# Graph attention and graph convolution layers by Strassen-Winograd block products

A Trainium2 kernel in Tile, and a series of changes to it. Each change is traced through the code, then its result is given.

The kernel normalises and transposes the node features, projects queries and values, adds the product of queries and features to twice the transposed adjacency and exponentiates it, then attends over the values and runs a normalised graph convolution. Most large products of `graph_layers_kernel` are split into seven block products (`p1` to `p7`, or `m1` and `p2` to `p7` in `Chain`), whose operands are blocks or sums and differences of blocks; `Chain` defers the end of each product group, `rest`, into the next group. Most SBUF tiles come from `arena`, one buffer per tag (`large`, `mid`, `half`, `quarter`), and PSUM tiles from eight bank tags, so successive stages take turns on the same slots. `nc.tensor` multiplies, `nc.vector` adds, `nc.scalar` exponentiates, `nc.sync` mostly loads and `nc.gpsimd` mostly stores. Tracked reads, writes and slot releases order them, and in the score loop `in_order` also records the traced order of the engines it is given.

## The inputs

The reference program's inputs, by name, type and shape:

~~~text
x: float32 [3327, 512]
adj: float32 [3327, 3327]
L0_gnn_Wq: float32 [512, 512]
L0_gnn_bq: float32 [512]
L0_gnn_Wk: float32 [512, 512]
L0_gnn_bk: float32 [512]
L0_gnn_Wv: float32 [512, 512]
L0_gnn_bv: float32 [512]
L1_gnn_W: float32 [512, 512]
~~~

## The kernel

This version passes the check below. Parts that the changes do not touch are left out, as marked.

~~~python
import itertools
import math
from contextlib import ExitStack, contextmanager
import concourse.bass as bass
import concourse.tile as tile
from concourse import mybir
from concourse.masks import make_identity
from concourse._compat import with_exitstack
F32 = mybir.dt.float32
AF = mybir.ActivationFunctionType
ALU = mybir.AluOpType
AX = mybir.AxisListType
P = 128
BW = 512
EPS = 1e-5
LOWEST = -3.4028234e38
SMALL, LARGE, RATIO = 1e-20, 1e20, 1024.0
ORDER = ("p5", "p1", "p6", "p7", "p2", "p3", "p4")
B_OF = {"p1": "B11", "p2": "B21", "p3": "B22", "p4": "T4", "p5": "T1", "p6": "T2", "p7": "T3"}
A_OF = {"p1": "A11", "p2": "A12", "p3": "S4", "p4": "A22", "p5": "S1", "p6": "S2", "p7": "S3"}
SUMS = ("S3", "S1", "S2", "S4")
HALF = 13
PAIRS = 6
STRIPS = (0, 14)
HT = (7, 6)
H = tuple(n * P for n in HT)
Q = tuple(n * P // 2 for n in HT)
@with_exitstack
def graph_layers_kernel(
    ctx: ExitStack,
    tc: tile.TileContext,
    x: bass.AP,
# ... lines 33 to 41 left out
):
    nc = tc.nc
    N = out.shape[0]
    NP, D = x.shape
    DC = D // P
    NT = NP // P
    scale = 1.0 / math.sqrt(D)
    E = D // 2
    def pieces(n):
        m = n - n % 16
        return [(0, m), (m, n)] if m and m < n else [(0, n)]
    def store(dst, src, n):
        for a, z in pieces(n):
            nc.gpsimd.dma_start(dst[a:z], src[a:z])
    arena = ctx.enter_context(tc.tile_pool(name="arena", bufs=1))
    banks = ctx.enter_context(tc.tile_pool(name="banks", bufs=1, space=bass.MemoryType.PSUM))
    def large(k, shape, name):
        return arena.tile(shape, F32, name=name, tag=f"large{k}")
    def mid(k, shape, name):
        return arena.tile(shape, F32, name=name, tag=f"mid{k}")
    def half(k, shape, name):
        return arena.tile(shape, F32, name=name, tag=f"half{k}")
    def quarter(k, shape, name):
        return arena.tile(shape, F32, name=name, tag=f"quarter{k}")
    def bank(k, name):
        return banks.tile([P, BW], F32, name=name, tag=f"bank{k}")
    def ring(*slots):
        turn = itertools.cycle(slots)
        def take(shape, name):
            kind, k = next(turn)
            return kind(k, shape, name)
        return take
    @contextmanager
    def in_order(*engines):
        traced = nc.cur_bb.bb.instructions
        before = traced[-1]
        yield
        begin = next(k for k in reversed(range(len(traced))) if traced[k] is before) + 1
        last = {}
        for ins in traced[begin:]:
            if ins.engine in engines:
                if ins.engine in last:
                    tc.add_manual_dep(ins, last[ins.engine].name,
                                      mybir.DependencyInfo(mybir.DependencyClass.NoSync, mybir.DependencyReason.DATA),
                                      reason="in_order")
                last[ins.engine] = ins
    const = ctx.enter_context(tc.tile_pool(name="const", bufs=1))
    dram = ctx.enter_context(tc.tile_pool(name="dram", bufs=1, space=bass.MemoryType.DRAM))
    small = ctx.enter_context(tc.tile_pool(name="small", bufs=4))
    ident = const.tile([P, P], F32, name="ident")
    make_identity(nc, ident)
    mhalf = const.tile([P, 1], F32, name="mhalf")
    nc.vector.memset(mhalf, -0.5)
    ones = const.tile([P, 1], F32, name="ones")
    nc.vector.memset(ones, 1.0)
    pad = const.tile([P, 1], F32, name="pad")
    nc.vector.memset(pad, 0.0)
    if N < NP:
        nc.gpsimd.affine_select(pad, pad, pattern=[[0, 1]], compare_op=ALU.is_gt, fill=-1000.0,
                                base=N - (NT - 1) * P, channel_multiplier=-1)
    padding = const.tile([P, 1], F32, name="padding")
    nc.vector.tensor_scalar(padding, pad, -1e-3, None, op0=ALU.mult)
    bq_sb = const.tile([P, DC], F32, name="bq_sb")
    nc.sync.dma_start(bq_sb, bq)
    tot = const.tile([P, NT], F32, name="tot")
    qd = dram.tile([P, DC, NP], F32, name="qd")
    vd = [dram.tile([P, 4, E], F32, name=f"vd{t}") for t in range(HALF)]
    pd = [[dram.tile([P, 4, H[s]], F32, name=f"p{s}_{t}") for t in range(HALF)] for s in range(2)]
    sumd = [[dram.tile([P, len(SUMS), H[s]], F32, name=f"sum{s}_{t}") for t in range(HALF)] for s in range(2)]
    x1d = [dram.tile([P, D], F32, name=f"x1d{i}") for i in range(NT)]
    rowd = [[dram.tile([P, D], F32, name=f"row{g}_{i}") for i in range(NT)] for g in range(2)]
    t2d = [[dram.tile([P, 4, P], F32, name=f"t2{g}_{t}") for t in range(PAIRS + 1)] for g in range(2)]
    def four_sums(o, g):
        nc.vector.tensor_add(o[:, 0:2], g[:, 0:4:3], g[:, 1:2].to_broadcast([P, 2, g.shape[-1]]))
        nc.vector.tensor_add(o[:, 2], o[:, 1], g[:, 0])
        nc.vector.tensor_add(o[:, 3], o[:, 2], g[:, 2])
    def four_differences(b):
        yield nc.vector.tensor_sub(b[4], b[0], b[1])
        yield nc.vector.tensor_add(b[5], b[3], b[4])
        yield nc.vector.tensor_sub(b[6], b[1], b[3])
        yield nc.vector.tensor_sub(b[7], b[2], b[5])
    def diagonal(a, r0, c0):
        lo, hi = max(r0, c0), min(r0 + P, c0 + a.shape[-1])
        return (slice(lo - c0, hi - c0), ident[:, lo - r0 : hi - r0]) if lo < hi else None
    def norm(src):
        st = small.tile([P, 6], F32, name="st")
        nc.vector.bn_stats(st, src)
        mv = small.tile([P, 2], F32, name="mv")
        nc.vector.bn_aggr(mv, st)
        ve = small.tile([P, 1], F32, name="ve")
        nc.vector.tensor_scalar(ve, mv[:, 1:2], EPS, None, op0=ALU.add)
        rstd = small.tile([P, 1], F32, name="rstd")
        nc.gpsimd.tensor_tensor(rstd, ve, mhalf, op=ALU.pow)
        nb = small.tile([P, 1], F32, name="nb")
        nc.vector.scalar_tensor_tensor(nb, mv[:, 0:1], -1.0, rstd, op0=ALU.mult, op1=ALU.mult)
        return rstd, nb
    PACKS = ((0, 3), (3, 3), (6, 3), (9, 4))
    A = {"m1": 0, "p2": 1, "p4": 2, "p5": 3, "p6": 4, "p7": 5, "p3": 6}
    B = {"m1": 0, "p2": 2, "p3": 3, "p5": 4, "p6": 5, "p7": 6, "p4": 7}
    hp = [large(k, [P, 7, 2, n * P], f"hp{k}") for k, (_, n) in enumerate(PACKS)]
    def h_of(t, product, c):
        k = next(k for k, (a, n) in enumerate(PACKS) if a <= t < a + n)
        o = (t - PACKS[k][0]) * P
        return hp[k][:, A[product], c, o : o + P]
    def psum_ring(*ks):
        turn = itertools.cycle(ks)
        return lambda name: bank(next(turn), name)
    x_bank, y_bank, z_bank, tp_bank = psum_ring(0, 1), psum_ring(2, 3), psum_ring(4, 5), psum_ring(6, 7)
    class Chain:
        before = None
        def __init__(self, product, first, more, last):
            X, Y, Z = x_bank("X"), y_bank("Y"), z_bank("Z")
            product(Y, "m1", True)
            first(0, Y, -1)
            product(Z, "p5", True)
            first(3, Z, -1)
            product(X, "p2", True)
            more(0, X)
            product(Y, "p6", False)
            first(1, Y, -1)
            Chain.finish()
            product(Z, "p3", False)
            more(1, Z)
            product(Y, "p7", False)
            more(3, Y)
            def rest():
                product(Y, "p4", False)
                first(2, Y, 1)
                last()
            Chain.before = rest
        @staticmethod
        def finish():
            if Chain.before:
                Chain.before()
            Chain.before = None
    x_ring = ring(*((mid, k) for k in (0, 1, 2, 5)))
    v_ring = ring(*((mid, k) for k in (9, 10, 11, 12, 3, 6, 7, 8)))
    def load_x(i, queue=nc.sync):
        xt = x_ring([P, D], "xt")
        queue.dma_start(xt, x[i * P : (i + 1) * P])
        return xt
    order = [(k, t + y * HALF) for k, (a, n) in enumerate(PACKS) for t in range(a, a + n) for y in range(2)]
    first = {i: load_x(i, nc.scalar) for _, i in order[:4]}
    def blocks(slots, name):
        return [b[:, k] for b in (half(j, [P, 2, 2, E], name) for j in slots) for k in range(2)]
    w_q, w_k = ([half(k, [P, 2, D], name) for k in slots] for name, slots in (("wq", (0, 1)), ("wk", (2, 3))))
    for c in range(DC):
        for w, src in ((w_q, wq), (w_k, wk)):
            nc.sync.dma_start(w[c // 2][:, c % 2], src[c * P : (c + 1) * P])
    bv_sb = quarter(0, [P, D], "bv_sb")
    nc.sync.dma_start(bv_sb, bass.AP(tensor=bv.tensor, offset=bv.offset, ap=[[0, P], [1, D]]))
    w_v = blocks(range(8, 12), "wv")
    for c in range(DC):
        for z in range(2):
            nc.sync.dma_start(w_v[2 * (c // 2) + z][:, c % 2], wvT[c * P : (c + 1) * P, z * E : (z + 1) * E])
    M = blocks(range(4, 8), "M")
    u = const.tile([P, DC], F32, name="u")
    ps = [bank(k, "mm") for k in range(DC)]
    for c in range(DC):
        for r in range(DC):
            nc.tensor.matmul(ps[r], w_q[c // 2][:, c % 2, r * P : (r + 1) * P], w_k[c // 2][:, c % 2],
                             start=c == 0, stop=c == DC - 1)
    for r in range(DC):
# ... lines 205 to 207 left out
    for r in range(DC):
        for c in range(DC):
            nc.tensor.matmul(pu[:, r : r + 1], w_k[c // 2][:, c % 2, r * P : (r + 1) * P], bq_sb[:, c : c + 1],
                             start=c == 0, stop=c == DC - 1)
    nc.vector.tensor_scalar(u, pu[:, :DC], scale, None, op0=ALU.mult)
    for b in (M, w_v):
        for _ in four_differences(b):
            pass
        nc.scalar.mul(b[0], b[0], -1.0)
    def h_transposed(k):
        a, n = PACKS[k]
        for _, i in (o for o in order if o[0] == k):
            xt = first.pop(i) if i in first else load_x(i)
            rstd, nb = norm(xt)
            nc.scalar.activation(xt, xt, AF.Relu, bias=nb, scale=rstd)
            pt = tp_bank("tp").rearrange("p (c e) -> p c e", c=DC)
            for c in range(DC):
                nc.tensor.transpose(pt[:, c], xt[:, c * P : (c + 1) * P], ident)
            w = slice((i % HALF - a) * P, (i % HALF - a + 1) * P)
            if i < HALF:
                nc.scalar.copy(hp[k][:, 0:2, :, w], pt.rearrange("p (a c) e -> p a c e", a=2))
            else:
                nc.scalar.copy(hp[k][:, 2, :, w], pt[:, 2:4])
                nc.vector.tensor_add(hp[k][:, 3, :, w], hp[k][:, 2, :, w], pt[:, 0:2])
                nc.vector.tensor_add(hp[k][:, 5, :, w], hp[k][:, 0, :, w], pt[:, 0:2])
        nc.vector.tensor_add(hp[k][:, 4], hp[k][:, 3], hp[k][:, 0])
        nc.vector.tensor_add(hp[k][:, 6], hp[k][:, 1], hp[k][:, 4])
    def project_q(k):
        a, n = PACKS[k]
        w = n * P
        qs = [half(12 + j, [P, 2, BW], "qs") for j in range(4)]
        def chain(o):
            def product(ps, name, start):
                for c in range(2):
                    nc.tensor.matmul(ps[:, :w], M[B[name]][:, c, o * P : (o + 1) * P], hp[k][:, A[name], c],
                                     start=start and c == 0, stop=c == 1, skip_group_check=True)
            def first(j, ps, sign):
                d = 2 * (j % 2) + o
                nc.scalar.activation(qs[j][:, o, :w], ps[:, :w], AF.Identity, bias=u[:, d : d + 1], scale=float(sign))
            def more(j, ps):
                nc.vector.tensor_add(qs[j][:, o, :w], qs[j][:, o, :w], ps[:, :w])
            def last():
                if o == 1:
                    for j in range(4):
                        y, z = divmod(j, 2)
                        i = (y * HALF + a) * P
                        nc.gpsimd.dma_start(qd[:, 2 * z : 2 * z + 2, i : i + w], qs[j][:, :, :w])
            Chain(product, first, more, last)
        for o in range(2):
            chain(o)
    def project_v(k):
        a, n = PACKS[k]
        def chain(t0, m):
            vs = [v_ring([P, 2, E], "vs")[:, :m] for _ in range(4)]
            def product(ps, name, start):
                for j in range(m):
                    for c in range(2):
                        nc.tensor.matmul(ps[:, j * E : (j + 1) * E], h_of(t0 + j, name, c), w_v[B[name]][:, c],
                                         start=start and c == 0 and j == 0, stop=c == 1, skip_group_check=True)
            def of(ps):
                return ps[:, : m * E].rearrange("p (j e) -> p j e", j=m)
            def first(j, ps, sign):
                z = j % 2
                bias = bv_sb[:, z * E : (z + 1) * E].unsqueeze(1).to_broadcast([P, m, E])
                (nc.vector.tensor_add if sign > 0 else nc.vector.tensor_sub)(vs[j], bias, of(ps))
            def more(j, ps):
                nc.vector.tensor_add(vs[j], vs[j], of(ps))
            def last():
                for j in range(m):
                    for y in range(4):
                        nc.gpsimd.dma_start(vd[t0 + j][:, y], vs[y][:, j])
            Chain(product, first, more, last)
        for t0 in range(a, a + n, 2):
            chain(t0, min(2, a + n - t0))
    h_transposed(0)
    for k in range(len(PACKS)):
        if k + 1 < len(PACKS):
            h_transposed(k + 1)
        project_q(k)
        project_v(k)
    groups = [(s, q) for s in range(2) for q in range(2)]
    g_rings = ring(*((mid, k) for k in range(4))), ring(*((mid, k) for k in range(4, 9)))
    o_ring = ring(*((mid, k) for k in range(9, 13)))
    q_slots = ((0, 1, 2, 3, 4, 5, 6, 7), (8, 9, 10, 11, 12, 13, 14, 15))
    def queries(n):
        s, q = groups[n]
        wd = Q[s]
        qt = [half(k, [P, 2, Q[0]], "qt")[:, :, :wd] for k in q_slots[n % 2][:4]]
        for k in range(2):
            for y in range(2):
                c = STRIPS[s] * P + y * H[s] + q * wd
                nc.sync.dma_start(qt[2 * k + y], qd[:, 2 * k : 2 * k + 2, c : c + wd])
        return qt
    def more_queries(n, qt):
        wd = Q[groups[n][0]]
        qt += [half(k, [P, 2, Q[0]], "qt")[:, :, :wd] for k in q_slots[n % 2][4:]]
        for _ in four_differences(qt):
            yield
        nc.scalar.mul(qt[0], qt[0], -1.0)
        yield
    def adjacency(s, q, t):
        wd, c = Q[s], q * Q[s]
        g = [take([P, 2, Q[0]], f"g{k}")[:, :, :wd] for k, take in enumerate(g_rings)]
        for k in range(2):
            r0, c0 = (k * HALF + t) * P, STRIPS[s] * P
            src = adjT[r0 : r0 + P, c0 : c0 + 2 * H[s]].rearrange("p (y w) -> p y w", y=2)
            nc.sync.dma_start(g[k], src[:, :, c : c + wd])
        return g
    def outer_sums(s, q, t, g):
        wd, c = Q[s], q * Q[s]
        pair = [o_ring([P, 2, Q[0]], "o")[:, :, :wd] for _ in range(2)]
        o = [pair[m // 2][:, m % 2] for m in range(4)]
        of = ((g[0][:, 0], g[0][:, 1]), (g[1][:, 1], g[0][:, 1]), (o[1], g[0][:, 0]), (o[2], g[1][:, 0]))
        crossing = []
        for n, parts in enumerate(((0, 2, 3), (0, 1, 2, 3), (3,), (1, 2, 3))):
            k, y = divmod(n, 2)
            d = diagonal(o[0], (k * HALF + t) * P, STRIPS[s] * P + y * H[s] + c)
            crossing += [(m, d) for m in parts] if d else []
        for m in range(4):
            nc.vector.tensor_add(o[m], *of[m])
            yield
            if m % 2 and not crossing:
                nc.gpsimd.dma_start(sumd[s][t][:, m - 1 : m + 1, c : c + wd], pair[m // 2])
        for k, (m, d) in enumerate(sorted(crossing, key=lambda mark: mark[0])):
            nc.vector.tensor_add(o[m][:, d[0]], o[m][:, d[0]], d[1])
            if k % 2:
                yield
        for m in range(2) if crossing else ():
            nc.gpsimd.dma_start(sumd[s][t][:, 2 * m : 2 * m + 2, c : c + wd], pair[m])
    def scores(s, q, t, qt, g):
        wd, c = Q[s], q * Q[s]
        a = [g[0][:, 0], g[0][:, 1], g[1][:, 0], g[1][:, 1]]
        def product(ps, name, start):
            for k in range(2):
                nc.tensor.matmul(ps[:, :wd], h_of(t, name, k), qt[B[name]][:, k], start=start and k == 0, stop=k == 1,
                                 skip_group_check=True)
        def settle(k):
            if k == 1 and t == HALF - 1:
                nc.scalar.activation(g[k], g[k], AF.Exp, bias=pad)
            else:
                nc.scalar.activation(g[k], g[k], AF.Exp)
            nc.gpsimd.dma_start(pd[s][t][:, 2 * k : 2 * k + 2, c : c + wd], g[k])
        def first(n, ps, sign):
            nc.vector.scalar_tensor_tensor(a[n], a[n], 2.0, ps[:, :wd], op0=ALU.mult,
                                           op1=ALU.add if sign > 0 else ALU.subtract)
            next(beside, None)
        def more(n, ps):
            nc.vector.tensor_add(a[n], a[n], ps[:, :wd])
            if n == 1:
                settle(0)
            next(beside, None)
        Chain(product, first, more, lambda: settle(1))
    steps = [(n, t) for n in range(len(groups)) for t in range(HALF)]
    coming = queries(0)
    for _ in more_queries(0, coming):
        pass
    ahead = [adjacency(*groups[n], t) for n, t in steps[:2]]
    for _ in outer_sums(*groups[0], 0, ahead[0]):
        pass
    with in_order(*(e.engine for e in (nc.vector, nc.tensor, nc.gpsimd, nc.sync))):
        for k, (n, t) in enumerate(steps):
            if t == 0:
                qt = coming
            g = ahead.pop(0)
            if k + 2 < len(steps):
                ahead.append(adjacency(*groups[steps[k + 2][0]], steps[k + 2][1]))
            pieces_of = []
            if k + 1 < len(steps):
                pieces_of.append(outer_sums(*groups[steps[k + 1][0]], steps[k + 1][1], ahead[0]))
            if n + 1 < len(groups):
                if t == 2:
                    coming = queries(n + 1)
                    pieces_more = more_queries(n + 1, coming)
                if t >= 6:
                    pieces_of.append(itertools.islice(pieces_more, 1))
            beside = itertools.chain(*pieces_of)
            scores(*groups[n], t, qt, g)
            for _ in beside:
                pass
        Chain.finish()
    ROLE = {"p1": 0, "p6": 2, "p7": 4, "p5": 6, "p2": 7, "p3": 1, "p4": 5, "p8": 3}
    def seven():
        return {r: bank(ROLE[r], r) for r in ("p1", "p6", "p7", "p5", "p2", "p3", "p4")}
    pt_ring = ring(*((half, k) for k in (0, 1, 2, 3)))
    o_ring2 = ring(*((half, k) for k in (4, 5, 6)))
    sum_ring = ring((half, 7), (half, 14))
    x_ring2 = ring(*((half, k) for k in (8, 9, 10, 11)))
    h_ring = ring((quarter, 0), (quarter, 1))
    b12_ring = ring(*((mid, k) for k in range(4, 8)))
    vr = {}
    def values(t):
        k = next((k for k, (a, n) in enumerate(PACKS) if a == t), None)
        if k is not None:
            pack = large(k, [P, PACKS[k][1], 7, E], f"vr{k}")
            vr.update({t + j: pack[:, j] for j in range(PACKS[k][1])})
        b12 = b12_ring([P, E], "b12")
        nc.sync.dma_start(vr[t][:, 0], vd[t][:, 0])
        nc.sync.dma_start(b12, vd[t][:, 1])
        nc.sync.dma_start(vr[t][:, 1:3], vd[t][:, 2:4])
        return [vr[t][:, 0], b12, *(vr[t][:, k] for k in range(1, 7))]
    def weights(s, k0, n, t):
        pt = pt_ring([P, 4, 2 * P], "pt")[:, :, : n * P]
        nc.sync.dma_start(pt, pd[s][t][:, :, k0 * P : (k0 + n) * P])
        return pt
    units = []
    for s in range(2):
        for k0 in range(0, HT[s], 2):
            n = min(2, HT[s] - k0)
            units += [(s, k0, n, t) for t in range(HALF)]
    pts, fresh = {}, {}
    def fetch(k):
        if k < len(units):
            if k < HALF:
                fresh[k] = values(units[k][3])
            pts[k] = weights(*units[k])
    def attend(s, k0, n, sums, ps):
# ... lines 424 to 436 left out
        s1, u, v, q = (mid(k, [P, 2 * E], nm)[:, :w2] for k, nm in enumerate(("s1", "u", "v", "q")))
        cx = [[mid(8 + 2 * y + z, [P, 2, E], f"cx{y}{z}") for z in range(2)] for y in range(2)]
        def part(y, z):
            return cx[y][z][:, :n]
        def by_tile(a):
            return a.rearrange("p (k e) -> p k e", k=n)
# ... lines 443 to 450 left out
        for m, i in enumerate(tiles):
            y, k = divmod(m, n)
            nc.vector.tensor_copy(tot[:, i : i + 1], ts[:, m : m + 1])
            rs = small.tile([P, 1], F32, name="rs")
            nc.vector.reciprocal(rs, tot[:, i : i + 1])
            xt = xts[m]
            for z in range(2):
                w = slice(z * E, (z + 1) * E)
                nc.vector.scalar_tensor_tensor(xt[:, w], cx[y][z][:, k], rs, xt[:, w], op0=ALU.mult, op1=ALU.add)
            nc.gpsimd.dma_start(x1d[i], xt)
            rstd, nb = norm(xt)
            h1 = h_ring([P, D], "h1")
            nc.scalar.activation(h1, xt, AF.Relu, bias=nb, scale=rstd)
            nc.gpsimd.dma_start(rowd[0][i], h1)
    for k in range(3):
        fetch(k)
    for k, (s, k0, n, t) in enumerate(units):
        fetch(k + 3)
        if k < HALF:
            for _ in four_differences(fresh.pop(k)):
                pass
        pt = pts.pop(k)
        o = o_ring2([P, 4, 2 * P], "o")[:, :, : n * P]
        four_sums(o, pt)
        if t == 0:
            ps = seven()
            sums = sum_ring([P, 2, 2 * P], "sums")[:, :, : n * P]
            nc.vector.tensor_add(sums, pt[:, 0:2], pt[:, 2:4])
        else:
            nc.vector.tensor_add(sums, sums, pt[:, 0:2])
            nc.vector.tensor_add(sums, sums, pt[:, 2:4])
# ... lines 482 to 484 left out
        ):
            for m in range(n):
                nc.tensor.matmul(ps[r][:, m * E : (m + 1) * E], a[:, m * P : (m + 1) * P], vr[t][:, b],
                                 start=t == 0 and m == 0, stop=t == HALF - 1, skip_group_check=True)
        if t == HALF - 1:
            attend(s, k0, n, sums, ps)
    def judge():
        if N < NP:
            other = small.tile([P, 1], F32, name="other")
            nc.vector.tensor_sub(other, tot[:, NT - 2 : NT - 1], tot[:, NT - 1 :])
            nc.vector.scalar_tensor_tensor(tot[:, NT - 1 :], other, padding, tot[:, NT - 1 :], op0=ALU.mult, op1=ALU.add)
        within = small.tile([P, NT], F32, name="within")
        nc.vector.tensor_scalar(within, tot, SMALL, None, op0=ALU.is_ge)
        good = small.tile([P, NT], F32, name="good")
        nc.vector.scalar_tensor_tensor(good, tot, LARGE, within, op0=ALU.is_le, op1=ALU.mult)
        most = small.tile([P, 2], F32, name="most")
# ... lines 501 to 506 left out
        one = small.tile([1, 4], F32, name="one")
# ... lines 508 to 514 left out
    sd = const.tile([P, NT], F32, name="sd")
    def prepare():
# ... lines 517 to 522 left out
        LD = adjT.shape[1]
        dg = const.tile([P, NT], F32, name="dg")
        with nc.allow_non_contiguous_dma(reason="the diagonal, once"):
            nc.sync.dma_start(dg, bass.AP(tensor=adjT.tensor, offset=adjT.offset, ap=[[LD + 1, P], [P * (LD + 1), NT]]))
        mh = const.tile([P, NT], F32, name="mh")
# ... lines 528 to 531 left out
    def view(k, j):
        if k not in parts:
            n = PACKS[k][1]
            parts[k] = large(k, [P, n, 4, Q[0]], f"part{k}")
        return parts[k][:, j]
    def turns(*views):
        turn = itertools.cycle(views)
        return lambda: view(*next(turn))
# ... lines 540 to 544 left out
    def set_up():
        free = [view(k, j)[:, 2 * m : 2 * m + 2] for k, j in ((2, 2), (3, 0), (3, 1), (3, 2), (3, 3)) for m in range(2)]
        free = [f.rearrange("p a w -> p (a w)") for f in free] + [mid(k, [P, H[0]], f"ct{k}") for k in range(10)]
        for s in range(2):
            cts[s] = [[free.pop()[:, : H[s]] for d in range(DC)] for y in range(2)]
        cts["to"] = [free.pop() for k in range(2)]
        cts["four"] = [f[:, m * Q[0] : (m + 1) * Q[0]] for f in (free.pop(), free.pop()) for m in range(2)]
# ... lines 552 to 571 left out
    class Right:
        def __init__(self, g, r, t):
            self.g, self.r = g, r
            self.its = (HALF - 1,) if t is None else (t, t + PAIRS)
            self.n = len(self.its)
            self.t2 = t2d[g][PAIRS if t is None else t]
        def rows(self, dst, h, z):
            for k, i in enumerate(self.its):
                src = rowd[self.g][h * HALF + i]
                nc.sync.dma_start(dst[:, k], src if z is None else src[:, z * E : (z + 1) * E])
        def load(self):
            n, r = self.n, self.r
# ... lines 584 to 588 left out
            if r in ("p7", "p4"):
                self.one = r_ring([P, 2, E], "rows")[:, :n]
                if r == "p7":
                    self.rows(self.one, 1, 1)
                else:
                    nc.sync.dma_start(self.one, self.t2[:, 0 : 2 * n].rearrange("p (k z) e -> p k (z e)", k=n))
            if r != "p5":
                self.rows(self.own, *{"p1": (0, 0), "p6": (1, 1), "p7": (0, 1), "p2": (1, 0), "p3": (1, 1), "p4": (1, 0)}[r])
        def make(self):
# ... lines 598 to 600 left out
            if r == "p6":
                nc.vector.tensor_add(own, own, self.two[:, :, 0:E])
                nc.vector.tensor_sub(own, own, self.two[:, :, E:D])
                nc.gpsimd.dma_start(self.t2[:, 0 : 2 * self.n], self.b[:, 0 : 2 * self.n])
            if r in ("p7", "p4"):
                nc.vector.tensor_sub(own, own, self.one)
            if self.n == 2:
                for _ in four_differences([self.b[:, k] for k in range(8)]):
                    pass
    class Step:
        def __init__(self, g, r, s, t, right):
            self.g, self.r, self.s, self.t, self.right = g, r, s, t, right
        def load(self):
            self.a = left(self.s, A_OF[self.r], self.t)
        def sums(self):
            if self.t is None:
                return
            self.o = o_ring3()[:, :, : Q[self.s]]
            four_sums(self.o, self.a.rearrange("p k y w -> p (k y) w"))
        def multiply(self, ps):
            a, b, w = self.a, self.right.b, Q[self.s]
            if self.t is None:
                for k, (y, z) in enumerate(((0, 0), (0, 1), (1, 0), (1, 1))):
                    nc.tensor.matmul(ps[("p2", "p3", "p4", "p8")[k]][:, :w], b[:, z], a[:, 0, y],
                                     start=k == 3, stop=True)
                return
# ... lines 627 to 630 left out
            ):
                nc.tensor.matmul(ps[r][:, :w], b[:, i], m, start=self.t == 0,
                                 stop=self.t == PAIRS - 1 and r in ("p1", "p5", "p6", "p7"))
    def gather(ct, r, s, ps):
        hw, qw = H[s], Q[s]
        def region(y, z):
            return [ct[y][2 * z + k] for k in range(2)]
# ... lines 638 to 646 left out
        def settle(w):
            for k in range(2):
                if r == "p6":
                    nc.vector.tensor_sub(r12[k][:, w], to[k][:, w], r11[k][:, w])
                elif r == "p7":
                    nc.vector.tensor_add(r21[k][:, w], to[k][:, w], r12[k][:, w])
                    nc.vector.tensor_sub(r12[k][:, w], r22[k][:, w], r12[k][:, w])
                    nc.vector.tensor_sub(r22[k][:, w], r21[k][:, w], r22[k][:, w])
                elif not place:
                    into = {"p2": r11, "p3": r12, "p4": r21}[r]
                    nc.vector.tensor_add(into[k][:, w], into[k][:, w], to[k][:, w])
# ... lines 658 to 672 left out
    def where(i):
        s = int(i >= STRIPS[1])
        return (s, *divmod(i - STRIPS[s], HT[s]))
    def temp(i):
        s, y, k = where(i)
        ps = bank(ROLE["p8"], "p8")
        for d in range(DC):
            nc.tensor.matmul(ps, cts[s][y][d][:, k * P : (k + 1) * P], w1[d], start=d == 0, stop=d == DC - 1)
        ts = ts_ring([P, D], "ts")
        nc.scalar.mul(ts, ps, sd[:, i : i + 1])
        nc.gpsimd.dma_start(rowd[1][i], ts)
    def finish(i, z=(0, 1), spot=None):
        s, y, k = where(i)
        n = min(P, N - i * P)
        c0, c1 = z[0] * E, (z[-1] + 1) * E
        xr = (xr_ring if spot is None else xr_last)([P, D], "xr")
        nc.sync.dma_start(xr[:, c0:c1], x1d[i][:, c0:c1])
        pt = bank(ROLE["p8"] if spot is None else spot, "pt")
        for d in range(c0 // P, c1 // P):
            nc.tensor.transpose(pt[:, d * P : (d + 1) * P], cts[s][y][d][:, k * P : (k + 1) * P], ident)
        o = (out_ring if spot is None else out_last)([P, D], "r")
        nc.scalar.activation(o[:, c0:c1], pt[:, c0:c1], AF.Relu, scale=sd[:, i : i + 1])
        nc.vector.tensor_add(o[:, c0:c1], o[:, c0:c1], xr[:, c0:c1])
        store(out[i * P : i * P + n, c0:c1], o[:n, c0:c1], n)
# ... lines 697 to 700 left out
    def number_of(g, r, s, t):
        return ((g * len(ORDER) + r) * 2 + s) * len(every) + t
    def at(k, what, *args):
        between.setdefault(k, []).append((what, args))
# ... lines 705 to 771 left out
):
    nc = tc.nc
    N, D = x.shape
    DC = D // P
    NT = (N + P - 1) // P
    NB = (N + BW - 1) // BW
    TB = BW // P
    scale = 1.0 / math.sqrt(D)
    def rows(i):
        return min(P, N - i * P)
    def width(b):
        return min(BW, N - b * BW)
    def tiles_of(b):
        return range(b * TB, min(NT, (b + 1) * TB))
    def pieces(n):
        m = n - n % 16
        return [(0, m), (m, n)] if m and m < n else [(0, n)]
    def load(dst, src, n):
        for a, z in pieces(n):
            nc.sync.dma_start(dst[a:z], src[a:z])
    def store(dst, src, n):
        for a, z in pieces(n):
            nc.gpsimd.dma_start(dst[a:z], src[a:z])
    const = ctx.enter_context(tc.tile_pool(name="const", bufs=1))
    held = ctx.enter_context(tc.tile_pool(name="held", bufs=1))
    work = ctx.enter_context(tc.tile_pool(name="work", bufs=2))
    psum = ctx.enter_context(tc.tile_pool(name="psum", bufs=2, space=bass.MemoryType.PSUM))
    dram = ctx.enter_context(tc.tile_pool(name="dram", bufs=1, space=bass.MemoryType.DRAM))
    ident = const.tile([P, P], F32, name="ident")
    make_identity(nc, ident)
    mhalf = const.tile([P, 1], F32, name="mhalf")
    nc.vector.memset(mhalf, -0.5)
    bq_sb = const.tile([P, DC], F32, name="bq_sb")
    nc.sync.dma_start(bq_sb, bq)
    qh = [held.tile([P, DC, TB * P if b < NB - 1 else len(tiles_of(b)) * P], F32, name=f"qh{b}")
          for b in range(NB)]
    def h1(i):
        b, t = divmod(i, TB)
        return qh[b][: rows(i), :, t * P : (t + 1) * P]
    x1d = [dram.tile([rows(i), D], F32, name=f"x1d{i}") for i in range(NT)]
    def layernorm(dst, src, n):
        st = work.tile([P, 6], F32, name="st")
        nc.vector.bn_stats(st[:n], src)
        mv = work.tile([P, 2], F32, name="mv")
        nc.vector.bn_aggr(mv[:n], st[:n])
        ve = work.tile([P, 1], F32, name="ve")
        nc.vector.tensor_scalar(ve[:n], mv[:n, 1:2], EPS, None, op0=ALU.add)
        rstd = work.tile([P, 1], F32, name="rstd")
        nc.gpsimd.tensor_tensor(rstd[:n], ve[:n], mhalf[:n], op=ALU.pow)
        nc.vector.tensor_scalar(dst, src, mv[:n, 0:1], rstd[:n], op0=ALU.subtract, op1=ALU.mult)
    with tc.tile_pool(name="kv", bufs=1) as kv:
        hT = [kv.tile([P, DC, width(b)], F32, name=f"hT{b}") for b in range(NB)]
        v = [kv.tile([P, D], F32, name=f"v{i}") for i in range(NT)]
        with tc.tile_pool(name="proj", bufs=1) as proj:
            def load_x(i):
                xt = proj.tile([P, D], F32, name="xt", bufs=4)
                load(xt, x[i * P : i * P + rows(i)], rows(i))
                return xt
            first = [load_x(i) for i in tiles_of(0)]
            w = {}
            def weight(nm, src, tag):
                w[nm] = proj.tile([P, DC, D], F32, name=f"w{nm}", tag=tag)
                nc.sync.dma_start(w[nm], src.rearrange("(c p) o -> p c o", p=P))
            weight("q", wq, "wqv")
            weight("k", wk, "wk")
            bv_sb = proj.tile([P, D], F32, name="bv_sb")
            nc.sync.dma_start(bv_sb, bass.AP(tensor=bv.tensor, offset=bv.offset, ap=[[0, P], [1, D]]))
            M = proj.tile([P, DC, D], F32, name="M")
            u = proj.tile([P, DC], F32, name="u")
            def merged():
                for r in range(DC):
                    ps = psum.tile([P, D], F32, name="mm", bufs=4)
# ... lines 844 to 847 left out
                for r in range(DC):
                    ps = psum.tile([P, D], F32, name="mm", bufs=4)
# ... lines 850 to 853 left out
            def h_transposed(b):
                for i in tiles_of(b):
                    n, t = rows(i), i % TB
                    xt = first[i] if b == 0 else load_x(i)
                    layernorm(xt[:n], xt[:n], n)
                    pt = psum.tile([P, DC, P], F32, name="tp")
                    for c in range(DC):
                        nc.tensor.transpose(pt[:, c, :n], xt[:n, c * P : (c + 1) * P], ident[:n, :n])
                    nc.scalar.activation(hT[b][:, :, t * P : t * P + n], pt[:, :, :n], AF.Relu)
            def project(b):
                wd = width(b)
                for o in range(DC):
                    ps = psum.tile([P, BW], F32, name="mm", bufs=4)
# ... lines 867 to 871 left out
                for i in tiles_of(b):
                    n, t = rows(i), i % TB
                    ps = psum.tile([P, D], F32, name="av")
# ... lines 875 to 886 left out
        sp = att.enter_context(tc.tile_pool(name="sp", bufs=2 * NB))
        S = {}
        def scores(i):
            n = rows(i)
            qb, t = divmod(i, TB)
            mx = work.tile([P, NB], F32, name="mx")
            ch = []
            for c in range(NB):
                wd = width(c)
                s = sp.tile([P, BW], F32, name="s")
                load(s[:n, :wd], adj[i * P : i * P + n, c * BW : c * BW + wd], n)
                ch.append(s)
            xt = work.tile([P, D], F32, name="xr")
            load(xt[:n], x[i * P : i * P + n], n)
            for c in range(NB):
                wd = width(c)
                ps = psum.tile([P, BW], F32, name="mm", bufs=4)
                for d in range(DC):
                    nc.tensor.matmul(ps[:n, :wd], qh[qb][:, d, t * P : t * P + n], hT[c][:, d, :],
                                     start=d == 0, stop=d == DC - 1)
                nc.vector.tensor_tensor_reduce(ch[c][:n, :wd], ch[c][:n, :wd], ps[:n, :wd], 2.0, LOWEST,
                                               op0=ALU.add, op1=ALU.max, accum_out=mx[:n, c : c + 1])
            nmx = work.tile([P, 1], F32, name="nmx")
            nc.vector.tensor_reduce(nmx[:n], mx[:n], axis=AX.X, op=ALU.max, negate=True)
            sums = work.tile([P, NB], F32, name="sums")
            for c in range(NB):
                wd = width(c)
                nc.scalar.activation(ch[c][:n, :wd], ch[c][:n, :wd], AF.Exp, bias=nmx[:n],
                                     accum_out=sums[:n, c : c + 1])
            tot = work.tile([P, 1], F32, name="tot")
            nc.vector.reduce_sum(tot[:n], sums[:n], axis=AX.X)
            rs = work.tile([P, 1], F32, name="rs")
            nc.vector.reciprocal(rs[:n], tot[:n])
            S[i] = ch, xt, rs
        def transposed(i, c):
            n = rows(i)
            pt = psum.tile([P, TB, P], F32, name="tp")
            sb = work.tile([P, TB, P], F32, name="pT", bufs=3)
# ... lines 925 to 934 left out
        def attend(i):
            n = rows(i)
            _, xt, rs = S[i]
            ps = psum.tile([P, D], F32, name="av")
# ... lines 939 to 948 left out
            y = work.tile([P, D], F32, name="y", bufs=1)
# ... lines 950 to 958 left out
    with tc.tile_pool(name="conv", bufs=1) as conv:
        w1 = conv.tile([P, DC, D], F32, name="w1")
        nc.sync.dma_start(w1, w1T.rearrange("(c p) o -> p c o", p=P))
        ts = [conv.tile([P, D], F32, name=f"ts{i}") for i in range(NT)]
        dg = [conv.tile([P, 1], F32, name=f"dg{i}") for i in range(NT)]
        sd = [conv.tile([P, 1], F32, name=f"sd{i}") for i in range(NT)]
        def chunk(j, b, diagonal):
            m, wd = rows(j), width(b)
            a = conv.tile([P, BW], F32, name="a", bufs=12)
            load(a[:m, :wd], adjT[j * P : j * P + m, b * BW : b * BW + wd], m)
            if j // TB == b:
# ... lines 970 to 972 left out
                if diagonal:
                    junk = conv.tile([P, P], F32, name="junk", bufs=2)
# ... lines 975 to 978 left out
        def temp(b, axt):
            for i in tiles_of(b):
                n, t = rows(i), i % TB
                ps = psum.tile([P, D], F32, name="av")
                for d in range(DC):
                    nc.tensor.matmul(ps[:n], axt[:, d, t * P : t * P + n], w1[:, d, :],
                                     start=d == 0, stop=d == DC - 1)
                nc.vector.tensor_scalar(ts[i][:n], ps[:n], sd[i][:n], None, op0=ALU.mult)
        waiting = None
        for b in range(NB):
            wd = width(b)
            acc = [psum.tile([P, BW], F32, name="mm", bufs=4) for _ in range(DC)]
            for j in range(NT):
                m = rows(j)
                a = chunk(j, b, True)
                for d in range(DC):
                    nc.tensor.matmul(acc[d][:, :wd], h1(j)[:, d, :], a[:m, :wd],
                                     start=j == 0, stop=j == NT - 1)
                if j == 1 and waiting:
                    temp(*waiting)
            axt = conv.tile([P, DC, BW], F32, name="axt", bufs=2)
# ... lines 1000 to 1003 left out
        for b in range(NB):
            its = tiles_of(b)
            acc = [psum.tile([P, D], F32, name="mm", bufs=4) for _ in its]
            res = []
            for i in its:
                xr = conv.tile([P, D], F32, name="x1", bufs=8)
                load(xr, x1d[i], rows(i))
                res.append(xr)
            for j in range(NT):
                m = rows(j)
                a = chunk(j, b, False)
                for t, i in enumerate(its):
                    n = rows(i)
                    nc.tensor.matmul(acc[t][:n], a[:m, t * P : t * P + n], ts[j][:m],
                                     start=j == 0, stop=j == NT - 1)
                if j == 1 and waiting:
                    temp(*waiting)
                    waiting = None
            for t, i in enumerate(its):
                n = rows(i)
                r = conv.tile([P, D], F32, name="r", bufs=4)
# ... lines 1025 to 1027 left out
def kernel(x, adj, L0_gnn_Wq, L0_gnn_bq, L0_gnn_Wk, L0_gnn_bk, L0_gnn_Wv, L0_gnn_bv, L1_gnn_W):
# ... lines 1029 to 1031 left out
    def plain(a):
        return np.ascontiguousarray(np.asarray(a))
    def padded(a):
        a = np.asarray(a)
        n = -(-a.shape[0] // P) * P
        t = np.zeros((n, a.shape[1] if a.shape[1] % P == 0 else n), a.dtype)
        t[: a.shape[0], : a.shape[1]] = a
        return t
    def turned(a):
        return np.ascontiguousarray(np.asarray(a).T)
    def columns(a):
        return np.ascontiguousarray(np.asarray(a).reshape(-1, P).T)
# ... lines 1044 to 1056 left out
    for name, a in ins.items():
        arrays[f"in_{name}_dram"] = a
        args.append(nc.dram_tensor(f"in_{name}_dram", a.shape, mybir.dt.from_np(a.dtype), kind="ExternalInput").ap())
    out = nc.dram_tensor("out_dram", x.shape, F32, kind="ExternalOutput").ap()
    with tile.TileContext(nc) as tc:
        with tc.tile_pool(name="flag", bufs=1) as flag:
            bad = flag.tile([1, 1], mybir.dt.int32, name="bad")
# ... lines 1064 to 1070 left out
~~~

## The check

Each version is built for the chip and then run in the instruction-level simulator with its race detector on. The run must end, and the outputs must be finite and agree with the reference within bounds. A version can fail by a data race (a PSUM bank conflict among them), a semaphore race, a deadlock, NaN or inf, wrong values, a read of memory that it has not written, or a refusal by the build. The simulator fills memory that was never written with NaN and refuses most reads of bytes that still belong to an earlier tile. Tile gives a tile its slot at its first write; tiles of one tag take their slots in the order in which the code first writes them, while other ready work may be reordered; a deadlock over slots is found when the kernel is built.

## Change 1, to the kernel above

~~~diff
--- before.py
+++ after.py
@@ -174,8 +174,8 @@
             if Chain.before:
                 Chain.before()
             Chain.before = None
-    x_ring = ring(*((mid, k) for k in (0, 1, 2, 5)))
-    v_ring = ring(*((mid, k) for k in (9, 10, 11, 12, 3, 6, 7, 8)))
+    x_ring = ring(*((mid, k) for k in range(4)))
+    v_ring = ring(*((mid, k) for k in range(5, 13)))
     def load_x(i, queue=nc.sync):
         xt = x_ring([P, D], "xt")
         queue.dma_start(xt, x[i * P : (i + 1) * P])
@@ -364,7 +364,7 @@
     ahead = [adjacency(*groups[n], t) for n, t in steps[:2]]
     for _ in outer_sums(*groups[0], 0, ahead[0]):
         pass
-    with in_order(*(e.engine for e in (nc.vector, nc.tensor, nc.gpsimd, nc.sync))):
+    with in_order(*(e.engine for e in (nc.vector, nc.tensor))):
         for k, (n, t) in enumerate(steps):
             if t == 0:
                 qt = coming
~~~

The change gives `x_ring` the slots `mid0` to `mid3` and `v_ring` the slots `mid5` to `mid12`, and leaves only `nc.vector` and `nc.tensor` in `in_order`. Two things are to be checked: whether the last `vs` tiles of `project_v` can be released before the `o` tiles of `outer_sums` need their slots, and whether `nc.gpsimd` and `nc.sync` need no recorded order in the score loop.

The eight chains of `project_v` take four `vs` tiles each, so the last one has `mid9` to `mid12`. `vs[0]`, `vs[1]` and `vs[3]` are computed before the block, and the unchained `nc.gpsimd` stores can free their slots. `vs[2]` is first written by `first(2, Y, 1)` in `rest`, which the first `scores` traces in `Chain.finish()`. By then `next(beside, None)` has written step 1's `o[0]` on `mid11`, so on that tag `vs[2]` comes after this `o` tile.

Step 1 has rows 128 to 255 against columns 0 to 447, so `crossing` is not empty: the diagonal add on `o[0]` and then its store are traced after `rest`. On the chained `nc.vector`, `first(2, Y, 1)` waits for `mid11`, `mid11` waits for the add, and the add stands behind `first(2, Y, 1)`. The circle is closed.

Leaving `nc.gpsimd` and `nc.sync` unchained cannot open it. Step 0 never reaches `settle`, so its `g` tiles keep `mid0` and `mid4`, and the loads of steps 4 and 5 wait for ever.

Verdict: it deadlocks.

Result: the version deadlocked.

~~~text
DeadlockException: Deadlock detected!
Tile g1_1608 (needed by I-1610, InstDMACopy from kernel.py::314) is waiting for a slot of tag 'mid4' of pool 'arena' (bufs=1); all of that tag's slots are held by g1_1444.
Tile vr0_3666 (needed by I-3668, InstDMACopy from kernel.py::404) is waiting for a slot of tag 'large0' of pool 'arena' (bufs=1); all of that tag's slots are held by hp0_250.
Tile qt_2121 (needed by I-2125, InstDMACopy from kernel.py::299) is waiting for a slot of tag 'half2' of pool 'arena' (bufs=1); all of that tag's slots are held by qt_1428.
Tile vr1_3685 (needed by I-3687, InstDMACopy from kernel.py::404) is waiting for a slot of tag 'large1' of pool 'arena' (bufs=1); all of that tag's slots are held by hp1_251.
[cut]
~~~

## Change 2, to the kernel above

~~~diff
--- before.py
+++ after.py
@@ -174,8 +174,8 @@
             if Chain.before:
                 Chain.before()
             Chain.before = None
-    x_ring = ring(*((mid, k) for k in (0, 1, 2, 5)))
-    v_ring = ring(*((mid, k) for k in (9, 10, 11, 12, 3, 6, 7, 8)))
+    x_ring = ring(*((mid, k) for k in range(4)))
+    v_ring = ring(*((mid, k) for k in range(5, 13)))
     def load_x(i, queue=nc.sync):
         xt = x_ring([P, D], "xt")
         queue.dma_start(xt, x[i * P : (i + 1) * P])
~~~

The change renumbers two rings, so that `x_ring` takes `mid0` to `mid3` and `v_ring` takes `mid5` to `mid12`. Two things are to be checked: whether the `xt` tiles on `mid3` are released before `adjacency` loads a `g0` tile there, and whether the deferred `rest` of the last `project_v` chain can run before any ordered instruction that waits for its `vs` slots.

All four `h_transposed` calls, with every access to an `xt` tile, are traced before the score loop; `mid3` is wanted by step 3's `g0`, loaded at `k` = 1. That place holds.

The last of eight `project_v` chains has `m` = 2 and its `vs` on `mid9` to `mid12`. Its `rest` is traced inside `in_order`, in the first `scores`. Step 0's `outer_sums`, traced before the block, writes `o[0]` on `mid9` and waits until `vs[0]` is released. The final read of `vs[0]` is the fifth store of `last()`; on the chained `nc.gpsimd` it follows the third, which reads `vs[2]`. `first(2, Y, 1)` writes `vs[2]`, and on the chained `nc.vector` it follows step 0's `first(0, Y, -1)`. That one overwrites `g[0][:, 0]`, which the waiting add must read first. The circle is closed.

`mid11` holds a second one: step 1's `o[0]` precedes `vs[2]` there, yet its diagonal add is traced behind `first(2, Y, 1)`. It is not reached, because the block's first `nc.vector` instruction is stuck.

Verdict: it deadlocks.

Result: the version deadlocked.

~~~text
DeadlockException: Deadlock detected!
Tile vr0_3666 (needed by I-3668, InstDMACopy from kernel.py::404) is waiting for a slot of tag 'large0' of pool 'arena' (bufs=1); all of that tag's slots are held by hp0_250.
Tile vr1_3685 (needed by I-3687, InstDMACopy from kernel.py::404) is waiting for a slot of tag 'large1' of pool 'arena' (bufs=1); all of that tag's slots are held by hp1_251.
Tile vr2_3783 (needed by I-3785, InstDMACopy from kernel.py::404) is waiting for a slot of tag 'large2' of pool 'arena' (bufs=1); all of that tag's slots are held by hp2_252.
Tile vr3_3874 (needed by I-3876, InstDMACopy from kernel.py::404) is waiting for a slot of tag 'large3' of pool 'arena' (bufs=1); all of that tag's slots are held by hp3_253.
[cut]
~~~

## Change 3, to the kernel above

~~~diff
--- before.py
+++ after.py
@@ -174,8 +174,8 @@
             if Chain.before:
                 Chain.before()
             Chain.before = None
-    x_ring = ring(*((mid, k) for k in (0, 1, 2, 5)))
-    v_ring = ring(*((mid, k) for k in (9, 10, 11, 12, 3, 6, 7, 8)))
+    x_ring = ring(*((mid, k) for k in range(4)))
+    v_ring = ring(*((mid, k) for k in range(5, 13)))
     def load_x(i, queue=nc.sync):
         xt = x_ring([P, D], "xt")
         queue.dma_start(xt, x[i * P : (i + 1) * P])
@@ -364,7 +364,7 @@
     ahead = [adjacency(*groups[n], t) for n, t in steps[:2]]
     for _ in outer_sums(*groups[0], 0, ahead[0]):
         pass
-    with in_order(*(e.engine for e in (nc.vector, nc.tensor, nc.gpsimd, nc.sync))):
+    with in_order(*(e.engine for e in (nc.tensor,))):
         for k, (n, t) in enumerate(steps):
             if t == 0:
                 qt = coming
~~~

The change moves `x_ring` to `mid0` to `mid3` and `v_ring` to `mid5` to `mid12`, and lets `in_order` chain only `nc.tensor`. Two things are to be checked: whether the last `vs` tiles and the first `o` tiles can take turns on `mid9` to `mid12` without a circular wait, and whether tile dependencies alone keep `outer_sums` reading `g` before `scores` overwrites it.

The last `project_v` chain has `vs[0]` to `vs[3]` on `mid9` to `mid12`; step 0's `o` tiles take `mid9` and `mid10`, step 1's take `mid11` and `mid12`. `vs[0]`, `vs[1]` and `vs[3]` get their last sums before the loop. `rest` traces their stores later, but no chain on `nc.gpsimd` holds them back, so three slots come free. On `mid11`, `vs[2]` is first written after step 1's `o[0]`. Step 1's adds and stores need only `g` tiles loaded before the block and no matmul, so they finish; then `first(2, Y, 1)` writes `vs[2]`. The `p4` product before it needs `more(3, Y)`, traced before the loop, and on the chained `nc.tensor` it stands behind step 0's `m1`, `p5`, `p2` and `p6`. Of these `p6` waits for `first(0, Y, -1)`, which waits for step 0's adds, and those need only step 0's `g` loads and the freed `mid9` and `mid10`. No wait leads back.

The four adds of `outer_sums` read all four parts of a step's `g`, and they are traced before that step's `scores`. The in-place writes through `a[n]` and in `settle` come later, so tracked write-after-read dependencies hold them behind the adds.

Verdict: it passes the check.

Result: the version passed the check.

## Change 4, to the kernel above

~~~diff
--- before.py
+++ after.py
@@ -350,12 +350,10 @@
         def first(n, ps, sign):
             nc.vector.scalar_tensor_tensor(a[n], a[n], 2.0, ps[:, :wd], op0=ALU.mult,
                                            op1=ALU.add if sign > 0 else ALU.subtract)
-            next(beside, None)
         def more(n, ps):
             nc.vector.tensor_add(a[n], a[n], ps[:, :wd])
             if n == 1:
                 settle(0)
-            next(beside, None)
         Chain(product, first, more, lambda: settle(1))
     steps = [(n, t) for n in range(len(groups)) for t in range(HALF)]
     coming = queries(0)
~~~

The change removes both `next(beside, None)` calls from `scores`, so the pieces of `outer_sums` and `more_queries` are all traced after the call of `scores`. Two things are to be checked: whether every piece is still traced before the step that overwrites its `g` or reads its `qt`, and whether the new `nc.vector` and `nc.gpsimd` orders leave every `mid` slot wait satisfiable.

`for _ in beside:` follows `scores` in every step, so `outer_sums` of step k+1 is traced whole between `scores` of step k and of step k+1, the first to overwrite its `g`. Of the `g` tiles, the deferred `rest` touches only step k's. `more_queries` has five pieces, four differences and one `nc.scalar.mul`; `itertools.islice(pieces_more, 1)` takes one per step from `t` = 6, so `qt` is complete at `t` = 10.

Each step takes two of the four `o` slots, so step k+1 waits for the stores of step k-1, traced before; the first two steps follow `vs` tiles of the seventh chain, whose `rest` ran in the eighth. Loads for step k+2 follow `g0` of step k-2 and `g1` of step k-3, both settled in traced order. One load precedes its release: step 2's `g1` on `mid6` waits for the last chain's `vs[1]` store in the first `scores`. Nothing there reads that `g1`, and the next `nc.sync` load is traced in step 1. Every chain can advance.

Verdict: it passes the check.

Result: the version passed the check.

## Change 5, on top of change 3

~~~diff
--- before.py
+++ after.py
@@ -467,8 +467,7 @@
     for k, (s, k0, n, t) in enumerate(units):
         fetch(k + 3)
         if k < HALF:
-            for _ in four_differences(fresh.pop(k)):
-                pass
+            four_differences(fresh.pop(k))
         pt = pts.pop(k)
         o = o_ring2([P, 4, 2 * P], "o")[:, :, : n * P]
         four_sums(o, pt)
~~~

The change replaces the loop over `four_differences(fresh.pop(k))` in the attention units with a bare call. Two things are to be checked: whether the `tensor_sub` and `tensor_add` instructions of `four_differences` are still traced by that call, and whether every slice of `vr[t]` that the matmuls read has been written by then.

`four_differences` consists of four `yield` statements, each with one `nc.vector` call. Python runs such a body only when the generator is iterated. The bare call builds a generator object and drops it, so neither `tensor_sub` nor `tensor_add` is traced.

`values(t)` loads `vr[t][:, 0]`, `vr[t][:, 1:3]` and the separate tile `b12`. In its list, places 4 to 7 are `vr[t][:, 3]` to `vr[t][:, 6]`, the outputs of the four missing instructions, so four of seven slices stay unwritten. `B_OF` gives `T1` to `T4` to `p5`, `p6`, `p7` and `p4`, and the matmuls take `vr[t][:, b]` as right operand.

The pack `vr0` lies on `large0`, which `hp0` held before: 7 × 2 × 384 = 5376 floats per partition, as many as 3 × 7 × 256. Slices 3 to 6 of `vr[0]` are floats 768 to 1791, which still belong to `hp0`. The simulator refuses the read in the first unit; a chip would multiply by old features and give wrong attention.

Verdict: it reads memory that it has not written, or goes out of bounds.

Result: the version read memory that it had not written, or went out of bounds.

~~~text
RuntimeError: Attempt to read data for sbuf tensor vr0_3666 (id: 476) accessed memory that's potentially conflicting with
  - hp0_250 (line 59, id: 14)
~~~

## Change 6, on top of change 3

~~~diff
--- before.py
+++ after.py
@@ -355,7 +355,6 @@
             nc.vector.tensor_add(a[n], a[n], ps[:, :wd])
             if n == 1:
                 settle(0)
-            next(beside, None)
         Chain(product, first, more, lambda: settle(1))
     steps = [(n, t) for n in range(len(groups)) for t in range(HALF)]
     coming = queries(0)
@@ -364,7 +363,7 @@
     ahead = [adjacency(*groups[n], t) for n, t in steps[:2]]
     for _ in outer_sums(*groups[0], 0, ahead[0]):
         pass
-    with in_order(*(e.engine for e in (nc.tensor,))):
+    with in_order(*(e.engine for e in (nc.sync,))):
         for k, (n, t) in enumerate(steps):
             if t == 0:
                 qt = coming
~~~

The change removes `next(beside, None)` from `more` in `scores` and makes `in_order` chain `nc.sync` in place of `nc.tensor`. Two things are to be checked: whether the pieces left in `beside` are all traced before a later step depends on them, and whether the fixed order of `nc.sync` loads, with the other engines unchained, leaves every `mid` and `bank` slot wait satisfiable.

`first` still calls `next(beside, None)`, and `for _ in beside:` drains the remainder after each `scores`. So `outer_sums` of step k+1 is traced before the `scores` that overwrites its `g`. The five pieces of `more_queries` fall at `t` = 6 to 10, before the next group reads `qt`.

The `nc.sync` chain holds only loads. Those for step k+2 take the slots of `g0` of step k-2 and `g1` of step k-3, whose `settle(1)` was traced by `scores` of step k-1; earlier holders on `mid0` to `mid8` end before the loop. `queries` at `t` = 2 follows readers traced by `t` = 0. On `mid9`, `mid10` and `mid12` the last `vs` tiles are complete before the loop and their unchained stores free them. On `mid11`, `vs[2]` follows step 1's `o[0]`, whose adds and stores need only `g` tiles loaded before the block. `X`, `Y` and `Z` alternate over two banks each, and a chain's `rest` is traced in the next chain, before its bank is wanted again. No wait closes a circle.

Verdict: it passes the check.

Result: the version passed the check.

## Change 7, to the kernel above

~~~diff
--- before.py
+++ after.py
@@ -364,7 +364,7 @@
     ahead = [adjacency(*groups[n], t) for n, t in steps[:2]]
     for _ in outer_sums(*groups[0], 0, ahead[0]):
         pass
-    with in_order(*(e.engine for e in (nc.vector, nc.tensor, nc.gpsimd, nc.sync))):
+    with in_order(*(e.engine for e in (nc.vector, nc.tensor))):
         for k, (n, t) in enumerate(steps):
             if t == 0:
                 qt = coming
~~~

The change drops `nc.gpsimd` and `nc.sync` from `in_order`, so that only `nc.vector` and `nc.tensor` are chained in the score loop. Two things are to be checked: whether the stores to `sumd` and `pd` can still release the `o` and `g` slots that the chained instructions wait for, and whether reordered `adjacency` and `queries` loads still respect every earlier holder of their slots.

`o_ring` has four slots and a step takes two, so step k+1's `o` tiles, traced during `scores` of step k, wait for those of step k-1. These were written and their `sumd` stores traced by the end of iteration k-2. For steps 0 and 1 the holders are `vs` tiles of the seventh `project_v` chain, whose `rest` ran in the eighth. A store waits only for the adds or the `Exp` that make its data, all earlier in the traced order, so unchained stores still release every slot the two chains want.

Loads for step k+2 take the slots of `g0` of step k-2 and `g1` of step k-3, settled by `scores` of step k-1. `queries` at `t` = 2 follows readers traced by `t` = 0. Reordering keeps the sequence within a tag, and a load gets its slot only after release. Step 2's `g1` on `mid6` waits for the last chain's `vs[1]` store, whose data is complete before the loop; its first reader is traced in step 1. Nothing waits in a circle.

Verdict: it passes the check.

Result: the version passed the check.

## Change 8, on top of change 3

~~~diff
--- before.py
+++ after.py
@@ -605,8 +605,7 @@
             if r in ("p7", "p4"):
                 nc.vector.tensor_sub(own, own, self.one)
             if self.n == 2:
-                for _ in four_differences([self.b[:, k] for k in range(8)]):
-                    pass
+                four_differences([self.b[:, k] for k in range(8)])
     class Step:
         def __init__(self, g, r, s, t, right):
             self.g, self.r, self.s, self.t, self.right = g, r, s, t, right
~~~

The change replaces the loop over `four_differences` in `Right.make` with a bare call on the eight slices of `self.b`. Two things are to be checked: whether all eight slices of `self.b` are written before `Step.multiply` reads them when `self.n == 2`, and whether the call by itself traces the four vector instructions.

When `self.n == 2`, the call names eight slices of `self.b`. Slices 0 to 3 are the sources: the `p6` branch stores exactly `self.b[:, 0 : 2 * self.n]`, four slices. `four_differences` writes `b[4]` to `b[7]` from them, so the four derived slices, 4 to 7, are what this line is there to make.

Its body holds four `yield` statements. The bare call creates a generator that nothing iterates, so its three `tensor_sub` and one `tensor_add` are never traced, and slices 4 to 7 receive no write from it.

`Step.multiply` reads `b[:, i]` for the block products, and `B_OF` gives `T1` to `T4` to four of the seven. `arena` has `bufs=1` and its tags are reused from stage to stage, so these slices of `self.b` still hold bytes of an earlier tile, and the simulator refuses the matmul's read. A chip would use the stale bytes as operands and corrupt the convolution. Steps with `self.t is None` read only `b[:, z]` and escape.

Verdict: it reads memory that it has not written, or goes out of bounds.

Result: the version read memory that it had not written, or went out of bounds.

~~~text
RuntimeError: Attempt to read data for sbuf tensor b_6431 (id: 948) accessed memory that's potentially conflicting with
  - qt_2887 (line 63, id: 402)
~~~

## Change 9, on top of change 6

~~~diff
--- before.py
+++ after.py
@@ -1,6 +1,6 @@
 import itertools
 import math
-from contextlib import ExitStack, contextmanager
+from contextlib import ExitStack
 import concourse.bass as bass
 import concourse.tile as tile
 from concourse import mybir
@@ -71,20 +71,6 @@
             kind, k = next(turn)
             return kind(k, shape, name)
         return take
-    @contextmanager
-    def in_order(*engines):
-        traced = nc.cur_bb.bb.instructions
-        before = traced[-1]
-        yield
-        begin = next(k for k in reversed(range(len(traced))) if traced[k] is before) + 1
-        last = {}
-        for ins in traced[begin:]:
-            if ins.engine in engines:
-                if ins.engine in last:
-                    tc.add_manual_dep(ins, last[ins.engine].name,
-                                      mybir.DependencyInfo(mybir.DependencyClass.NoSync, mybir.DependencyReason.DATA),
-                                      reason="in_order")
-                last[ins.engine] = ins
     const = ctx.enter_context(tc.tile_pool(name="const", bufs=1))
     dram = ctx.enter_context(tc.tile_pool(name="dram", bufs=1, space=bass.MemoryType.DRAM))
     small = ctx.enter_context(tc.tile_pool(name="small", bufs=4))
@@ -116,10 +102,10 @@
         nc.vector.tensor_add(o[:, 2], o[:, 1], g[:, 0])
         nc.vector.tensor_add(o[:, 3], o[:, 2], g[:, 2])
     def four_differences(b):
-        yield nc.vector.tensor_sub(b[4], b[0], b[1])
-        yield nc.vector.tensor_add(b[5], b[3], b[4])
-        yield nc.vector.tensor_sub(b[6], b[1], b[3])
-        yield nc.vector.tensor_sub(b[7], b[2], b[5])
+        nc.vector.tensor_sub(b[4], b[0], b[1])
+        nc.vector.tensor_add(b[5], b[3], b[4])
+        nc.vector.tensor_sub(b[6], b[1], b[3])
+        nc.vector.tensor_sub(b[7], b[2], b[5])
     def diagonal(a, r0, c0):
         lo, hi = max(r0, c0), min(r0 + P, c0 + a.shape[-1])
         return (slice(lo - c0, hi - c0), ident[:, lo - r0 : hi - r0]) if lo < hi else None
@@ -211,8 +197,7 @@
                              start=c == 0, stop=c == DC - 1)
     nc.vector.tensor_scalar(u, pu[:, :DC], scale, None, op0=ALU.mult)
     for b in (M, w_v):
-        for _ in four_differences(b):
-            pass
+        four_differences(b)
         nc.scalar.mul(b[0], b[0], -1.0)
     def h_transposed(k):
         a, n = PACKS[k]
@@ -301,10 +286,8 @@
     def more_queries(n, qt):
         wd = Q[groups[n][0]]
         qt += [half(k, [P, 2, Q[0]], "qt")[:, :, :wd] for k in q_slots[n % 2][4:]]
-        for _ in four_differences(qt):
-            yield
+        four_differences(qt)
         nc.scalar.mul(qt[0], qt[0], -1.0)
-        yield
     def adjacency(s, q, t):
         wd, c = Q[s], q * Q[s]
         g = [take([P, 2, Q[0]], f"g{k}")[:, :, :wd] for k, take in enumerate(g_rings)]
@@ -317,8 +300,10 @@
         wd, c = Q[s], q * Q[s]
         pair = [o_ring([P, 2, Q[0]], "o")[:, :, :wd] for _ in range(2)]
         o = [pair[m // 2][:, m % 2] for m in range(4)]
-        of = ((g[0][:, 0], g[0][:, 1]), (g[1][:, 1], g[0][:, 1]), (o[1], g[0][:, 0]), (o[2], g[1][:, 0]))
-        crossing = []
+        nc.vector.tensor_add(o[0], g[0][:, 0], g[0][:, 1])
+        nc.vector.tensor_add(o[1], g[1][:, 1], g[0][:, 1])
+        nc.vector.tensor_add(o[2], o[1], g[0][:, 0])
+        nc.vector.tensor_add(o[3], o[2], g[1][:, 0])
         for n, parts in enumerate(((0, 2, 3), (0, 1, 2, 3), (3,), (1, 2, 3))):
             k, y = divmod(n, 2)
             d = diagonal(o[0], (k * HALF + t) * P, STRIPS[s] * P + y * H[s] + c)
@@ -350,7 +335,6 @@
         def first(n, ps, sign):
             nc.vector.scalar_tensor_tensor(a[n], a[n], 2.0, ps[:, :wd], op0=ALU.mult,
                                            op1=ALU.add if sign > 0 else ALU.subtract)
-            next(beside, None)
         def more(n, ps):
             nc.vector.tensor_add(a[n], a[n], ps[:, :wd])
             if n == 1:
@@ -358,32 +342,22 @@
         Chain(product, first, more, lambda: settle(1))
     steps = [(n, t) for n in range(len(groups)) for t in range(HALF)]
     coming = queries(0)
-    for _ in more_queries(0, coming):
-        pass
-    ahead = [adjacency(*groups[n], t) for n, t in steps[:2]]
-    for _ in outer_sums(*groups[0], 0, ahead[0]):
-        pass
-    with in_order(*(e.engine for e in (nc.sync,))):
-        for k, (n, t) in enumerate(steps):
-            if t == 0:
-                qt = coming
-            g = ahead.pop(0)
-            if k + 2 < len(steps):
-                ahead.append(adjacency(*groups[steps[k + 2][0]], steps[k + 2][1]))
-            pieces_of = []
-            if k + 1 < len(steps):
-                pieces_of.append(outer_sums(*groups[steps[k + 1][0]], steps[k + 1][1], ahead[0]))
-            if n + 1 < len(groups):
-                if t == 2:
-                    coming = queries(n + 1)
-                    pieces_more = more_queries(n + 1, coming)
-                if t >= 6:
-                    pieces_of.append(itertools.islice(pieces_more, 1))
-            beside = itertools.chain(*pieces_of)
-            scores(*groups[n], t, qt, g)
-            for _ in beside:
-                pass
-        Chain.finish()
+    more_queries(0, coming)
+    ahead = [adjacency(*groups[n], t) for n, t in steps[:1]]
+    for k, (n, t) in enumerate(steps):
+        if t == 0:
+            qt = coming
+        if k + 1 < len(steps):
+            ahead.append(adjacency(*groups[steps[k + 1][0]], steps[k + 1][1]))
+        g = ahead.pop(0)
+        outer_sums(*groups[n], t, g)
+        scores(*groups[n], t, qt, g)
+        if n + 1 < len(groups):
+            if t == 4:
+                coming = queries(n + 1)
+            if t == 8:
+                more_queries(n + 1, coming)
+    Chain.finish()
     ROLE = {"p1": 0, "p6": 2, "p7": 4, "p5": 6, "p2": 7, "p3": 1, "p4": 5, "p8": 3}
     def seven():
         return {r: bank(ROLE[r], r) for r in ("p1", "p6", "p7", "p5", "p2", "p3", "p4")}
@@ -466,8 +440,7 @@
     for k, (s, k0, n, t) in enumerate(units):
         fetch(k + 3)
         if k < HALF:
-            for _ in four_differences(fresh.pop(k)):
-                pass
+            four_differences(fresh.pop(k))
         pt = pts.pop(k)
         o = o_ring2([P, 4, 2 * P], "o")[:, :, : n * P]
         four_sums(o, pt)
@@ -604,8 +577,7 @@
             if r in ("p7", "p4"):
                 nc.vector.tensor_sub(own, own, self.one)
             if self.n == 2:
-                for _ in four_differences([self.b[:, k] for k in range(8)]):
-                    pass
+                four_differences([self.b[:, k] for k in range(8)])
     class Step:
         def __init__(self, g, r, s, t, right):
             self.g, self.r, self.s, self.t, self.right = g, r, s, t, right
~~~

The change removes `in_order`, makes `four_differences` and `more_queries` plain functions, edits `outer_sums`, and has the score loop call the last two directly with one step of `adjacency` lookahead. Two things are to be checked: whether each `qt` is complete before the next group's `scores` reads it, and whether the direct call of `outer_sums` runs its whole body and fills `sumd`.

`more_queries` no longer contains a `yield`, and neither does `four_differences`, so `more_queries(n + 1, coming)` at `t` = 8 runs to its end: four differences and the `nc.scalar.mul`. `queries` has loaded the first four `qt` tiles at `t` = 4, and `qt = coming` follows at `t` = 0 of the next group. Each `qt` is complete.

`outer_sums` still contains two `yield` statements, one in `for m in range(4)` and one under `if k % 2`. It is a generator function, and the loop's `outer_sums(*groups[n], t, g)` only makes an object that nothing iterates. The four new adds, the diagonal adds and both `nc.gpsimd.dma_start(sumd[s][t]...)` lines are never traced.

`A_OF` gives `S1` to `S4` to four of the products, and `sumd` is made to hold these four sums. A sum of `sumd[0][0]` is 128 × 896 elements in memory never written, all NaN. The body also uses `of` and `crossing`, which the diff removes; that fault is not met, because the body never starts.

Verdict: it produces NaN or inf.

Result: the version produced NaN or inf.

~~~text
NonfiniteError: sum0_0_132 has 114688 nan elements, 100%
~~~
